# A change to a kernel

A Trainium2 kernel in raw Bass for eight cores. Each change is traced through the code before it is run; then its result is given, and at the end why.

## The inputs

From the reference program:

~~~python
kernel_name = 'mk_macaron_d1_jaxref_1024_f2a6c1'
def setup_inputs(seed: int = 0):
    np.random.seed(seed)
    _w = jnp.asarray
    def _L0_attn_setup():
        import jax, jax.numpy as jnp
        import numpy as np
        DIM = 1024
        HEADS = 16
        KDIM = DIM // 2
        VDIM = DIM
        DK = KDIM // HEADS
        DV = VDIM // HEADS
        LOW = 16
        NORMALIZER = 16.0
        EPS = 1e-05
        B, T = (2, 4096)
        def _gla_scan(q, k, v, gk):
            scale = DK ** (-0.5)
            def step(h, inp):
                qt, kt, vt, gt = inp
                h = h * jnp.exp(gt)[..., None] + kt[..., None] * vt[..., None, :]
                ot = jnp.einsum('bhk,bhkv->bhv', qt * scale, h)
                return (h, ot)
            h0 = jnp.zeros((q.shape[0], HEADS, DK, DV), q.dtype)
            xs = tuple((jnp.moveaxis(a, 1, 0) for a in (q, k, v, gk)))
            _, o = jax.lax.scan(step, h0, xs)
            return jnp.moveaxis(o, 0, 1)
        key = jax.random.key(seed)
        ks = jax.random.split(key, 9)
        def lin(k, sh, fan_in):
            return jax.random.normal(k, sh, jnp.float32) * fan_in ** (-0.5)
        return {'x': jax.random.normal(ks[0], (B, T, DIM), jnp.float32), 'Wq': lin(ks[1], (DIM, KDIM), DIM), 'Wk': lin(ks[2], (DIM, KDIM), DIM), 'Wv': lin(ks[3], (DIM, VDIM), DIM), 'Wgk1': lin(ks[4], (DIM, LOW), DIM), 'Wgk2': lin(ks[5], (LOW, KDIM), LOW), 'bgk2': jnp.zeros((KDIM,), jnp.float32), 'Wg': lin(ks[6], (DIM, VDIM), DIM), 'gnw': jnp.ones((DV,), jnp.float32), 'Wo': lin(ks[7], (VDIM, DIM), VDIM)}
    _L0_attn_in = _L0_attn_setup()
    def _L0_ffn_setup():
        import jax, jax.numpy as jnp
        import numpy as np
        INT8_MAX = 127.0
        def _absmax_scale(x, axes):
            amax = jnp.max(jnp.abs(x), axis=axes, keepdims=True)
            return jnp.maximum(amax, 1e-12) / INT8_MAX
        key = jax.random.key(seed)
        k1, k2 = jax.random.split(key)
        lhs = jax.random.normal(k1, (4, 8192, 1024), dtype=jnp.float32)
        rhs = jax.random.normal(k2, (1024, 1024), dtype=jnp.float32)
        return {'lhs': lhs, 'rhs': rhs}
    _L0_ffn_in = _L0_ffn_setup()
    _d = {
        "L0_attn_x": _L0_attn_in["x"],
        "L0_attn_Wq": _L0_attn_in["Wq"],
        "L0_attn_Wk": _L0_attn_in["Wk"],
        "L0_attn_Wv": _L0_attn_in["Wv"],
        "L0_attn_Wgk1": _L0_attn_in["Wgk1"],
        "L0_attn_Wgk2": _L0_attn_in["Wgk2"],
        "L0_attn_bgk2": _L0_attn_in["bgk2"],
        "L0_attn_Wg": _L0_attn_in["Wg"],
        "L0_attn_gnw": _L0_attn_in["gnw"],
        "L0_attn_Wo": _L0_attn_in["Wo"],
        "L0_ffn_rhs": _L0_ffn_in["rhs"],
    }
    _x0 = _d["L0_attn_x"]
    _d["L0_attn_x"] = jax.random.normal(jax.random.fold_in(jax.random.key(seed), 1), (1, 16384, 1024), dtype=_x0.dtype)
    del _x0
    return _d
~~~

## The kernel

This version passes the check below. Parts that the changes do not touch are left out, as marked.

~~~python
import contextlib
import numpy as np
import concourse.bass as bass
import concourse.mybir as mybir
from concourse.bass_utils import run_bass_kernel_spmd
F32 = mybir.dt.float32
BF16 = mybir.dt.bfloat16
I32 = mybir.dt.int32
AF = mybir.ActivationFunctionType
ALU = mybir.AluOpType
AX = mybir.AxisListType
D = 1024
H = 16
DK = 32
DV = 64
KD = 512
LOW = 16
EPS = 1e-5
SCALE = DK ** -0.5
NORM = 16.0
ROUND = 12582912.0
GMIN = -40.0
class Signal:
    def __init__(self, sem, keys):
        self.sem = sem
# ... lines 26 to 30 left out
def build_program(ntm=16, ntp=6):
    NP, NM = ntp // 2, ntm // 2
    NR = NP + NM
# ... lines 34 to 37 left out
    wk_d = nc.dram_tensor("wk", [D, KD], F32, kind="ExternalInput")
    wv_d = nc.dram_tensor("wv", [D, D], F32, kind="ExternalInput")
    wgk1_d = nc.dram_tensor("wgk1", [D, LOW], F32, kind="ExternalInput")
    wgk2_d = nc.dram_tensor("wgk2", [LOW, KD], F32, kind="ExternalInput")
    bgk2_d = nc.dram_tensor("bgk2", [KD], F32, kind="ExternalInput")
    wg_d = nc.dram_tensor("wg", [D, D], F32, kind="ExternalInput")
    gnw_d = nc.dram_tensor("gnw", [DV], F32, kind="ExternalInput")
    wo_d = nc.dram_tensor("wo", [D, D], F32, kind="ExternalInput")
    wf_d = nc.dram_tensor("wf", [D, D], F32, kind="ExternalInput")
    x2_d = nc.dram_tensor("x2s", [ntm * 128, D], F32)
    o_d = nc.dram_tensor("os", [ntm * 128, 2 * D], BF16)
# ... lines 49 to 51 left out
    sb = lambda name, cols, dt=F32: ctx.enter_context(nc.sbuf_tensor(name, [128, cols], dt))
    sem = lambda name: ctx.enter_context(nc.semaphore(name))
    WF = sb("WF", 8 * D, BF16)
    WQ = sb("WQ", 2 * 8 * KD, BF16)
    WK = sb("WK", 2 * 8 * KD, BF16)
    WV = sb("WV", 2 * 8 * D, BF16)
    WG = sb("WG", 2 * 8 * D, BF16)
    WG1 = sb("WG1", 8 * 2 * LOW, BF16)
    WG2 = sb("WG2", KD)
    BG = sb("BG", 4)
    GNP = sb("GNP", 1)
    ABC = sb("ABC", D)
# ... lines 64 to 70 stand in the diff
    SCR = sb("SCR", D)
    T1 = sb("T1", D, BF16)
    UQT = sb("UQT", 2 * D, BF16)
    UTH = sb("UTH", 8 * 256, BF16)
    UTL = sb("UTL", 8 * 256, BF16)
    ZS = sb("ZS", 256)
    BC = sb("BC", 4 * 256)
    EP = sb("EP", 4 * 256)
    QT = sb("QT", 4 * 256)
    KT = sb("KT", 4 * 256)
    KHN = sb("KHN", KD)
    VS = sb("VS", 2 * D)
    AM = sb("AM", 16 * 128)
    HS = sb("HS", 4 * DV)
    HBD = sb("HBD", 4 * 128)
    GS = sb("GS", 8 * 256)
    GT = sb("GT", 512)
    R0 = sb("R0", D)
    OFS = sb("OFS", 2 * D, BF16)
    BN = sb("BN", 24)
# ... lines 91 to 104 stand in the diff
    fronts = [(n, il) for n in range(NR) for il in range(2)]
    main = [(r, il) for r in range(NP, NR) for il in range(2)]
    halves = lambda keys: [k + (h,) for k in keys for h in range(2)]
    rounds = [(r,) for r in range(NR)]
# ... lines 109 to 112 left out
    def signal(name, keys):
        S[name] = Signal(sem(name), keys)
    for nm in ("t_uq", "t_u", "v_t1", "v_x2", "v_var2", "v_u", "v_ul", "a_uq", "a_istd2", "a_uh"):
        signal(nm, fronts)
    for nm in ("t_tk", "t_s", "v_h", "a_khn"):
        signal(nm, fronts[:-1])
    for nm in ("t_f1", "v_f1", "t_v", "a_v"):
        signal(nm, halves(fronts))
    for nm in ("t_z", "t_gk", "a_z", "a_abs", "a_l", "a_ep", "a_em", "v_m", "v_bc", "v_var", "a_istd"):
        signal(nm, rounds)
    for nm in ("t_q", "v_qt"):
        signal(nm, halves(mains))
    for nm in ("t_k", "v_kt"):
        signal(nm, halves(rounds))
# ... lines 127 to 157 stand in the diff
    def done(ins, name, *key):
        s = S[name]
        s.passed += 1
        assert s.when[key] == s.passed, (name, key)
        ins.then_inc(s.sem, 1)
# ... lines 163 to 166 left out
    unit_bank, unit_free, unit_ends = {}, {}, []
    def plan_unit(key, end):
        unit_bank[key] = len(unit_ends) % 2
        unit_free[key] = unit_ends[-2] if len(unit_ends) > 1 else None
        unit_ends.append(end)
    def plan_f1(n, il):
        for h in range(2):
            plan_unit(("f", n, il, h), ("v_f1", n, il, h))
    def plan_v(r, il, h):
        plan_unit(("v", r, il, h), ("a_v", r, il, h))
# ... lines 177 to 183 stand in the diff
            for h in range(2):
# ... lines 185 to 197 left out
    for t in range(ntm):
# ... lines 199 to 235 stand in the diff
                ins = e.matmul(ps, UQT[:, il * D + dt * 128:il * D + (dt + 1) * 128],
                               WF[:, dt * D + h * 512:dt * D + (h + 1) * 512], start=(dt == 0), stop=(dt == 7))
            done(ins, "t_f1", n, il, h)
# ... lines 239 to 260 stand in the diff
            for dt in range(8):
                c = lo * 8 * D + dt * D + h * 512
# ... lines 263 to 273 stand in the diff
                    dt = 4 * c + g
                    ins = e.matmul(bank(5)[g * 32:(g + 1) * 32, 0:256], WG1[:, dt * 32:(dt + 1) * 32],
                                   x[:, dt * 256:(dt + 1) * 256], start=(x is UTH and c == 0),
                                   stop=(x is UTL and c == 1), tile_position=(0, g * 32))
        done(ins, "t_z", r)
    def pe_gk(e, r):
        e.wait_ge(*at("a_z", r))
        if r > 0:
            e.wait_ge(*at("v_h", r - 1, 1))
# ... lines 283 to 286 left out
    def pe_qk(e, nm, w, r, u):
        ps = unit(e, nm, r, u)
        if nm == "k" and r == 0 and u == 0:
            e.wait_ge(*at("g_wk", 7))
        if nm == "q" and r == NP and u == 0:
            e.wait_ge(*at("g_lo", "wq", 7))
        for m in range(2):
            mc = 2 * u + m
            n = 0
            for lo, x in ((0, UTH), (0, UTL), (1, UTH)):
                for dt in range(8):
                    c = lo * 8 * KD + dt * KD + mc * 128
                    ins = e.matmul(ps[:, m * 256:(m + 1) * 256], w[:, c:c + 128], x[:, dt * 256:(dt + 1) * 256],
# ... lines 300 to 306 stand in the diff
            e.wait_ge(*at("g_lo", "wg", 7))
        for m in range(2):
            j = (2 * (u % 2) + m) * 2 + pr
            n = 0
            for lo, x in ((0, UTH), (0, UTL), (1, UTH)):
                for dt in range(8):
                    c = lo * 8 * D + dt * D + j * 128
# ... lines 314 to 326 stand in the diff
        done(ins, "t_tk", r, il)
    def pe_s(e, r, il):
# ... lines 329 to 331 left out
        if not is_main(r):
            if r > 0 and il == 0:
                e.wait_ge(*at("v_h", r - 1, 0))
        else:
            if il == 0 and r == NP:
                e.wait_ge(*at("v_h", r - 1, 1))
            if il == 1 and r + 1 < NR:
                e.wait_ge(*at("v_ul", r + 1, 0))
        for mc in range(4):
            for hh in range(4):
                h = mc * 4 + hh
                ins = e.matmul(bank(b)[hh * 32:(hh + 1) * 32, mc * DV:(mc + 1) * DV],
                               KHN[:, h * 32:(h + 1) * 32], VS[:, il * D + h * DV:il * D + (h + 1) * DV],
                               start=True, stop=True, tile_position=(0, hh * 32))
        done(ins, "t_s", r, il)
    def pe_a(e, r, il):
        e.wait_ge(*at("v_qt", r, 1))
# ... lines 349 to 355 stand in the diff
                cols = slice(mc * 256 + il * 128, mc * 256 + (il + 1) * 128)
                ins = e.matmul(bank(4 + hh)[:, mc * 128:(mc + 1) * 128], KT[rows, cols], QT[rows, cols],
                               start=True, stop=True, tile_position=(hh * 32, 0))
        done(ins, "t_a", r, il)
    def pe_o(e, r, il):
        e.wait_ge(*at("v_am", r, il))
        e.wait_ge(*at("a_v", r, il, 1))
        if il == 0:
            if r + 1 < NR:
                e.wait_ge(*at("a_khn", r, 1))
# ... lines 366 to 372 stand in the diff
                    h = mc * 4 + hh
                    e.matmul(bank(2 + pr)[par * 64:(par + 1) * 64, mc * 128:(mc + 1) * 128],
                             VS[:, il * D + h * DV:il * D + (h + 1) * DV],
# ... lines 376 to 378 left out
        for mc in range(4):
            for pr in range(2):
                rows = slice(pr * 64, (pr + 1) * 64)
                ins = e.matmul(bank(2 + pr)[:, mc * 128:(mc + 1) * 128], HBD[rows, mc * 128:(mc + 1) * 128],
                               QT[rows, mc * 256 + il * 128:mc * 256 + (il + 1) * 128],
                               start=False, stop=(mc == 3), tile_position=(pr * 64, 0), skip_group_check=True)
        done(ins, "t_o", r, il)
    def pe_ms(e, r, il):
        if il == 0:
# ... lines 388 to 406 stand in the diff
                for j in range(8):
                    b = xo + (j % 2) * 512 + (j // 2) * 128
# ... lines 409 to 417 stand in the diff
        done(ins, "t_uqb", t)
# ... lines 419 to 425 stand in the diff
            done(ins, "t_f2", t, h)
# ... lines 427 to 443 stand in the diff
            pe_v(e, r, 1, 1)
            if not is_main(r):
                pe_uq(e, r + 1, 0)
                pe_qk(e, "k", WK, r, 0)
# ... lines 448 to 472 left out
            pe_g(e, r, 1)
            pe_s(e, r, 0)
            if more:
                pe_tk(e, r, 1)
# ... lines 477 to 491 stand in the diff
            if t <= ntm:
# ... lines 493 to 497 left out
    def dve_setup(e):
        e.memset(HS[:, :], 0.0)
        e.memset(KHN[:, 0:128], 1.0)
# ... lines 501 to 558 stand in the diff
        e.bn_stats(BN[:, il * 12:il * 12 + 6], src[:, 0:512])
        e.bn_stats(BN[:, il * 12 + 6:il * 12 + 12], src[:, 512:1024])
        e.drain()
        return e.bn_aggr(MV[:, 2 * il:2 * il + 2], BN[:, il * 12:il * 12 + 12])
    def dve_stats(e, n):
        for il in range(2):
            dst = (YB, SCR)[il]
# ... lines 566 to 585 left out
        for il in range(2):
            y = (YB, SCR)[il]
            e.tensor_scalar(y[:, :], y[:, :], AA[:, il:il + 1], ROUND, ALU.mult, op1=ALU.add)
    def dve_magic(e, n, il):
        if il == 1:
            e.wait_ge(*at("t_uq", n, 0))
        elif n > 0:
            e.wait_ge(*at("t_uq", n - 1, 1))
        e.drain()
        done(e.tensor_scalar(T1[:, :], (YB, SCR)[il][:, :], -ROUND, None, ALU.add), "v_t1", n, il)
# ... lines 596 to 602 stand in the diff
        ins = e.scalar_tensor_tensor(row(il), R0[:, :], SL[:, il:il + 1], row(il), ALU.mult, ALU.add)
# ... lines 604 to 611 left out
    def dve_ul(e, n, il):
        e.wait_ge(*at("a_uh", n, il))
        cols = lambda u: u[:, :].rearrange("p (c x) -> p c x", x=256)[:, :, il * 128:(il + 1) * 128]
        ps = PS[2 + il][:, :].rearrange("p (c x) -> p c x", x=128)
        done(e.tensor_tensor(cols(UTL), ps, cols(UTH), ALU.subtract), "v_ul", n, il)
# ... lines 617 to 659 left out
        done(e.tensor_tensor(hs, hs, last.broadcast_to([128, 4, DV]), ALU.mult), "v_h", r, il)
# ... lines 661 to 664 left out
    def dve_gs(e, r, u):
# ... lines 666 to 688 stand in the diff
            ps = bank(h) if t % 2 == 0 else bank(6 + h)
            done(e.tensor_tensor(x[:, c], x[:, c], ps, ALU.add), "v_x3", t, h)
# ... lines 691 to 718 left out
            done(e.tensor_tensor(R0[:, c], bank(2 + h), ABC[:, c], ALU.mult), "v_f2", t, h)
        e.drain()
        done(e.scalar_tensor_tensor(x, R0[:, :], STB[:, 8 + t % 4:9 + t % 4], x, ALU.mult, ALU.add), "v_y", t)
    def vector_body(e):
        dve_setup(e)
        for il in range(2):
            dve_apply(e, 0, il)
        for il in range(2):
# ... lines 727 to 737 stand in the diff
                dve_magic(e, r + 1, 0)
            if r > NP:
# ... lines 740 to 768 left out
            dve_gs(e, r, 0)
            dve_gc(e, r, 1)
            dve_h(e, r, 0)
            dve_gs(e, r, 1)
# ... lines 773 to 787 stand in the diff
            if t < ntm:
# ... lines 789 to 791 left out
    def act_istd(e, n):
        e.wait_ge(*at("v_var", n))
        e.activation(LNV, MV[:, 1:4:2], AF.Ln, bias=EPS)
        e.drain()
        done(e.activation(IST, LNV, AF.Exp, scale=-0.5), "a_istd", n)
# ... lines 797 to 801 left out
    def act_uq(e, n, il):
        e.wait_ge(*at("t_uq", n, il))
        done(e.copy(UQT[:, il * D:(il + 1) * D], bank(6 + il).bitcast(BF16)), "a_uq", n, il)
    def act_uh(e, n, il):
        e.wait_ge(*at("t_u", n, il))
        done(e.copy(UTH[:, :].rearrange("p (c x) -> p c x", x=256)[:, :, il * 128:(il + 1) * 128],
                    PS[2 + il][:, :].rearrange("p (c x) -> p c x", x=128)), "a_uh", n, il)
# ... lines 809 to 845 left out
    def act_sq(e, r, il):
# ... lines 847 to 849 left out
        e.drain()
# ... lines 851 to 864 stand in the diff
        n = (r - NP) * 2 + il
        e.wait_ge(*((d_o, 16 * n) if n > 0 else (d_gwo, 32 * 8)))
        done(e.copy(OFS[:, 0:D], R0[:, :]), "a_ofh", r, il)
    def act_istdb(e, t):
        e.wait_ge(*at("v_varb", t))
        i = t % 2
        e.activation(STB[:, 4 + i:5 + i], MV[:, 2 * i + 1:2 * i + 2], AF.Ln, bias=EPS)
        e.drain()
        done(e.activation(STB[:, 2 + i:3 + i], STB[:, 4 + i:5 + i], AF.Exp, scale=-0.5), "a_istdb", t)
# ... lines 874 to 907 stand in the diff
            act_uh(e, 0, il)
        for r in range(NR):
            more = r + 1 < NR
            act_v(e, r, 0, 0)
            if r > NP:
# ... lines 913 to 918 stand in the diff
                act_ofh(e, r - 1, 1)
# ... lines 920 to 940 left out
            if more:
                act_khn(e, r, 1)
            act_sg(e, r, 1)
            act_g(e, r, 2)
# ... lines 945 to 959 stand in the diff
                act_istdb(e, t)
            if t <= ntm:
                act_uqb(e, t - 1)
    def gpsimd_body(e):
        e.iota(ST[:, 1:2].bitcast(I32), [[0, 1]], channel_multiplier=1)
# ... lines 965 to 979 stand in the diff
            w, c = todo[i]
            ncol = KD if w == "wq" else D
            if i >= 4:
                e.wait_ge(*at("g_lo", *todo[i - 4]))
            e.dma_start(STG[i % 4][:, 0:ncol], dram[w][c * 128:(c + 1) * 128, :]).then_inc(d_gst[i % 4], 16)
        for i in range(3):
            load(i)
        for i, (w, c) in enumerate(todo):
# ... lines 988 to 998 left out
            else:
                dst = WQ if w == "wq" else WG
# ... lines 1001 to 1009 left out
        for r in range(NP - 1, NR):
            for il in range(2):
                if (r, il) == (NP - 1, 0) or (r, il) == (NR - 1, 1):
                    continue
                e.wait_ge(*at("v_h", r, il))
                if is_main(r):
                    e.wait_ge(*at("t_o", r, il))
                src = HS[:, :].rearrange("p (c x) -> p c x", x=DV)
                dst = HBD[:, :].rearrange("p (c y x) -> p c y x", y=2, x=DV)
# ... lines 1019 to 1021 left out
    def x_load(e, n, il):
        if n > 0:
            e.wait_ge(*at("v_u", n - 1, il))
            if is_main(n - 1):
                e.wait_ge(d_x2[il], 16 * (n - NP))
        e.dma_start(row(il), x_d[(2 * n + il) * 128:(2 * n + il + 1) * 128, :]).then_inc(d_x[il], 16)
    def x_spill(e, n, il):
        t = (n - NP) * 2 + il
        e.wait_ge(*at("v_x2", n, il))
        e.dma_start(x2_d[t * 128:(t + 1) * 128, :], row(il)).then_inc(d_x2[il], 16)
    def o_store(e, r, il):
# ... lines 1033 to 1058 stand in the diff
                    x_spill(e, n, il)
            if n + 1 < NR:
                for il in range(2):
                    x_load(e, n + 1, il)
# ... lines 1063 to 1065 left out
        e.wait_ge(*at("t_v", NR - 1, 1, 1))
        e.wait_ge(d_gwo, 32 * 8)
        for c in range(8):
            e.dma_start(WV[:, c * D:(c + 1) * D], woh_d[c * 128:(c + 1) * 128, :]).then_inc(d_wo, 16)
# ... lines 1070 to 1083 stand in the diff
        block.tensor(tensor_body)
        block.vector(vector_body)
# ... lines 1086 to 1092 left out
def kernel(L0_attn_x, L0_attn_Wq, L0_attn_Wk, L0_attn_Wv, L0_attn_Wgk1,
# ... lines 1094 to 1102 left out
    ws = {
# ... lines 1104 to 1107 left out
    ws = {k: np.ascontiguousarray(np.asarray(v, dtype=np.float32))
# ... lines 1109 to 1116 left out
~~~

## The check

Each version is built for the chip and then run in the instruction-level simulator with its race detector on. The run must end, and the outputs must be finite and agree with the reference within bounds. A version can fail by a data race, a semaphore race, a deadlock, NaN or inf, wrong values, a read of memory that it has not written, or a refusal by the build. The simulator fills memory that was never written with NaN and refuses most reads of bytes that still belong to an earlier tile.

## Change 1, to the kernel above

~~~diff
--- before.py
+++ after.py
@@ -64,7 +64,8 @@
     IDF = sb("IDF", 128)
     IDB = sb("IDB", 128, BF16)
     MASK = sb("MASK", 128, BF16)
-    ONESB = sb("ONESB", 128)
+    MEAN = sb("MEAN", 32)
+    BACK = sb("BACK", 128)
     PAR = sb("PAR", 2)
     XS = sb("XS", 2 * D)
     YB = sb("YB", D)
@@ -91,14 +92,16 @@
     MV = sb("MV", 4)
     ST = sb("ST", 16)
     STB = sb("STB", 16)
+    AMC = sb("AMC", 64)
     AMX8, RS8, SL8 = sb("AMX8", 8), sb("RS8", 8), sb("SL8", 8)
     PS = [ctx.enter_context(nc.psum_tensor(f"PS{i}", [128, 1024], F32)) for i in range(4)]
     def bank(i, n=1):
         return PS[i // 2][:, (i % 2) * 512:(i % 2 + n) * 512]
     WFS = WG[:, :].bitcast(F32)
-    WKS = WQ[:, :].bitcast(F32)
     STG = [AM[:, 0:D], AM[:, D:2 * D], GS[:, 0:D], GS[:, D:2 * D]]
-    ABX, DG = KT, QT
+    WVS = STG + [WQ[:, c * 2 * D:(c + 1) * 2 * D].bitcast(F32) for c in range(4)]
+    WKS = [STG[c // 2][:, (c % 2) * KD:(c % 2 + 1) * KD] for c in range(8)]
+    DG, DGS = QT, VS
     W1S = BC[:, 0:8 * LOW]
     OT = [WQ[:, i * 2 * D:(i + 1) * 2 * D] for i in range(4)]
     X2 = [WK[:, i * 2 * D:(i + 1) * 2 * D].bitcast(F32) for i in range(4)]
@@ -127,31 +130,38 @@
     for nm in ("t_a", "t_o", "v_am", "a_ofh", "v_ofl"):
         signal(nm, main)
     signal("g_hbd", [(NP - 1, 1)] + main[:-1])
-    for nm in ("a_sq", "t_ms", "a_ms", "a_rs", "v_of"):
+    for nm in ("a_sq", "a_rb", "v_or", "v_of"):
         signal(nm, halves(main))
+    for nm in ("t_ms", "a_rs", "t_rb"):
+        signal(nm, main)
     for nm in ("t_g", "a_g", "v_gc", "a_sg"):
         signal(nm, units)
     for nm in ("t_wo", "v_x3", "t_f2", "v_f2"):
         signal(nm, halves(tiles))
     for nm in ("v_varb", "a_istdb", "v_t1b", "t_uqb", "a_uqb", "v_y"):
         signal(nm, tiles)
-    for nm in ("g_const", "v_const", "t_abt", "v_dg", "t_bc", "a_rsb", "v_wf"):
+    for nm in ("g_const", "v_const", "v_w1", "v_sl", "v_dg", "t_rsb", "a_dgs", "t_abc", "a_abc"):
         signal(nm, [()])
     chunks8 = [(c,) for c in range(8)]
-    for nm in ("a_wvh", "v_wvl", "g_wkh", "g_wk", "v_wfm"):
+    A_ROUND = (0, 2, 4, 6)
+    for nm in ("a_wvh", "g_wvl", "g_wkh", "g_wk", "v_wfm"):
         signal(nm, chunks8)
+    signal("t_wft", chunks8)
+    signal("v_wft", chunks8)
+    signal("a_wfm", [(c,) for c in A_ROUND])
+    signal("a_wfr", [(c,) for c in A_ROUND])
+    signal("v_wfr", [(c,) for c in range(8) if c not in A_ROUND])
     signal("g_hi", [(w, c) for w in ("wq", "wg", "wo") for c in range(8)])
     signal("g_lo", [(w, c) for w in ("wq", "wg", "wo") for c in range(8)])
     signal("g_sc", chunks8)
-    signal("a_abw", chunks8)
-    signal("v_abw", chunks8[1:])
     d_x, d_x2 = [sem("d_x0"), sem("d_x1")], [sem("d_x20"), sem("d_x21")]
     d_wf = [sem(f"d_wf{c}") for c in range(8)]
     d_wk = [sem(f"d_wk{c}") for c in range(2)]
-    d_st = [sem(f"d_st{c}") for c in range(4)]
+    d_wv = [sem(f"d_wv{c}") for c in range(8)]
     d_gst = [sem(f"d_gst{c}") for c in range(4)]
     d_small, d_gwo, d_wo, d_o = sem("d_small"), sem("d_gwo"), sem("d_wo"), sem("d_o")
-    d_b = [sem(f"d_b{i}") for i in range(4)]
+    d_bo = [sem(f"d_bo{i}") for i in range(4)]
+    d_bx = [sem(f"d_bx{i}") for i in range(4)]
     d_y = [sem(f"d_y{i}") for i in range(4)]
     def at(name, *key):
         return S[name].sem, S[name].when[key]
@@ -177,7 +187,6 @@
     def plan_k(r, u):
         plan_unit(("k", r, u), ("v_kt", r, u))
     plan_f1(0, 0)
-    plan_f1(0, 1)
     for r in range(NR):
         more = r + 1 < NR
         for il in range(2):
@@ -199,37 +208,51 @@
         if t % 2 == 0:
             for h in range(2):
                 plan_unit(("w", t, h), ("v_x3", t, h))
+    def f1_bank(n, il, h):
+        return bank(2 + h) if (n, il) == (0, 1) else bank(unit_bank["f", n, il, h])
     def unit(e, *key):
         if unit_free[key] is not None:
             e.wait_ge(*at(*unit_free[key]))
         return bank(unit_bank[key])
     def pe_setup(e):
         e.wait_ge(*at("v_const"))
-        e.wait_ge(*at("v_abw", 7))
-        for j in range(8):
-            ins = e.transpose(bank(4 + j // 4)[:, (j % 4) * 128:(j % 4 + 1) * 128],
-                              ABX[:, j * 128:(j + 1) * 128], IDF[:, :])
-        done(ins, "t_abt")
+        for c in range(8):
+            e.wait_ge(d_wf[c], 16)
+            if c >= 2:
+                e.wait_ge(*at("v_wft", c - 2))
+            for j in range(8):
+                ins = e.transpose(bank(2 * (c % 2) + j // 4)[:, (j % 4) * 128:(j % 4 + 1) * 128],
+                                  WFS[:, c * D + j * 128:c * D + (j + 1) * 128], IDF[:, :])
+            done(ins, "t_wft", c)
         e.wait_ge(*at("v_dg"))
-        for i, src in enumerate((DG, ABX)):
-            for h in range(2):
-                ins = e.matmul(bank(4 + 2 * i + h), KHN[:, 0:128], src[:, h * 512:(h + 1) * 512],
-                               start=True, stop=True)
-        done(ins, "t_bc")
+        for h in range(2):
+            ins = e.matmul(bank(4 + h), KHN[:, 0:128], DG[:, h * 512:(h + 1) * 512], start=True, stop=True)
+        done(ins, "t_rsb")
+        pe_uq(e, 0, 0)
+        pe_uq(e, 0, 1)
+        e.wait_ge(*at("a_dgs"))
+        e.wait_ge(*at("a_uq", 0, 1))
+        for h in range(2):
+            ins = e.matmul(bank(6 + h), KHN[:, 0:128], DGS[:, h * 512:(h + 1) * 512], start=True, stop=True)
+        done(ins, "t_abc")
+        for dt in range(8):
+            e.wait_ge(*at("a_wfr" if dt in A_ROUND else "v_wfr", dt))
+            for il in range(2):
+                for h in range(2):
+                    ins = e.matmul(f1_bank(0, il, h), UQT[:, il * D + dt * 128:il * D + (dt + 1) * 128],
+                                   WF[:, dt * D + h * 512:dt * D + (h + 1) * 512], start=(dt == 0), stop=(dt == 7))
+                    if dt == 7:
+                        done(ins, "t_f1", 0, il, h)
     def pe_uq(e, n, il):
         e.wait_ge(*at("v_t1", n, il))
         if n > NP + 1:
-            e.wait_ge(*at("a_ms", n - 2, 1, 1))
-        elif n == 0:
-            e.wait_ge(*at("a_rsb"))
+            e.wait_ge(*at("a_rb", n - 2, 1, 1))
         for dt in range(8):
             ins = e.transpose(bank(6 + il).bitcast(BF16)[:, dt * 128:(dt + 1) * 128],
                               T1[:, dt * 128:(dt + 1) * 128], IDB[:, :])
         done(ins, "t_uq", n, il)
     def pe_f1(e, n, il):
         e.wait_ge(*at("a_uq", n, il))
-        if n == 0:
-            e.wait_ge(*at("v_wf"))
         for h in range(2):
             ps = unit(e, "f", n, il, h)
             for dt in range(8):
@@ -239,22 +262,19 @@
     def pe_u(e, n, il):
         e.wait_ge(*at("v_u", n, il))
         if n > NP:
-            if il == 0:
-                e.wait_ge(*at("v_am", n - 1, 1))
-            else:
-                e.wait_ge(*at("a_ms", n - 1, 0, 1))
-        elif n > 0 and il == 1:
-            e.wait_ge(*at("v_h", n - 1, 1))
+            e.wait_ge(*at("a_rb", n - 1, 0, il))
+        elif il == 1:
+            e.wait_ge(*(at("v_h", n - 1, 1) if n > 0 else at("a_abc")))
         src = (YB, SCR)[il]
         for dt in range(8):
             ins = e.transpose(bank(4 + 2 * il + dt // 4)[:, (dt % 4) * 128:(dt % 4 + 1) * 128],
                               src[:, dt * 128:(dt + 1) * 128], IDF[:, :])
         done(ins, "t_u", n, il)
-    def pe_v(e, r, il, h):
+    def pe_v(e, r, il, h, between=()):
         if h == 0:
             e.wait_ge(*at("v_ul", r, il))
         if r == 0 and il + h == 0:
-            e.wait_ge(*at("v_wvl", 7))
+            e.wait_ge(*at("g_wvl", 7))
         ps = unit(e, "v", r, il, h)
         n = 0
         for x, lo in ((UTH, 0), (UTH, 1), (UTL, 0)):
@@ -263,11 +283,16 @@
                 ins = e.matmul(ps, x[:, dt * 256 + il * 128:dt * 256 + (il + 1) * 128], WV[:, c:c + 512],
                                start=(n == 0), stop=(n == 23))
                 n += 1
+                for k, other in between:
+                    if k == n:
+                        other()
         done(ins, "t_v", r, il, h)
     def pe_z(e, r):
         e.wait_ge(*at("v_ul", r, 1))
+        if r > NP:
+            e.wait_ge(*at("a_rb", r - 1, 1, 0))
         if r == 0:
-            e.wait_ge(*at("v_const"))
+            e.wait_ge(*at("v_w1"))
         for x in (UTH, UTL):
             for c in range(2):
                 for g in range(4):
@@ -300,7 +325,7 @@
                                    start=(n == 0), stop=(n == 23))
                     n += 1
         done(ins, "t_" + nm, r, u)
-    def pe_g(e, r, u, between=None):
+    def pe_g(e, r, u, between=()):
         pr = u // 2
         ps = unit(e, "g", r, u)
         if r == NP and u == 0:
@@ -314,13 +339,14 @@
                     ins = e.matmul(ps[:, m * 256:(m + 1) * 256], WG[:, c:c + 128], x[:, dt * 256:(dt + 1) * 256],
                                    start=(n == 0), stop=(n == 23))
                     n += 1
-            if m == 0 and between is not None:
-                between()
+                    for k, other in between:
+                        if k == 24 * m + n:
+                            other()
         done(ins, "t_g", r, u)
     def pe_tk(e, r, il):
         e.wait_ge(*at("v_kt", r, 1))
         if r > NP and il == 0:
-            e.wait_ge(*at("v_of", r - 1, 1, 1))
+            e.wait_ge(*at("v_or", r - 1, 1, 1))
         for mc in range(4):
             ins = e.transpose(bank(2)[:, mc * 128:(mc + 1) * 128],
                               KT[:, mc * 256 + il * 128:mc * 256 + (il + 1) * 128], IDF[:, :])
@@ -349,7 +375,7 @@
         if il == 0:
             e.wait_ge(*at("v_m", r))
             if r + 1 == NR:
-                e.wait_ge(*at("a_ms", r - 1, 1, 1))
+                e.wait_ge(*at("a_rb", r - 1, 1, 1))
         for mc in range(4):
             for hh in range(4):
                 rows = slice(hh * 32, (hh + 1) * 32)
@@ -366,7 +392,7 @@
             e.wait_ge(*at("v_h", r, 0))
         for pr in range(2):
             if il == 1:
-                e.wait_ge(*at("v_of", r, 0, pr))
+                e.wait_ge(*at("v_or", r, 0, pr))
             for mc in range(4):
                 for par in range(2):
                     hh = pr * 2 + par
@@ -388,19 +414,30 @@
             e.wait_ge(*at("v_am", r, 1))
         elif r + 1 < NR:
             e.wait_ge(*at("v_ul", r + 1, 1))
-        for pr in range(2):
-            e.wait_ge(*at("a_sq", r, il, pr))
-            ins = e.matmul(bank(6 + pr), ONESB[:, :], R0[:, pr * 512:(pr + 1) * 512], start=True, stop=True)
-            done(ins, "t_ms", r, il, pr)
-    def pe_wo(e, t):
-        e.wait_ge(d_b[t % 4], 32 * (t // 4 + 1))
+        for g in range(4):
+            if g % 2 == 0:
+                e.wait_ge(*at("a_sq", r, il, g // 2))
+            ins = e.matmul(bank(6)[g * 32:(g + 1) * 32, 0:256], MEAN[:, :], R0[:, g * 256:(g + 1) * 256],
+                           start=True, stop=True, tile_position=(0, g * 32))
+        done(ins, "t_ms", r, il)
+    def pe_rb(e, r, il):
+        e.wait_ge(*at("a_rs", r, il))
+        if il == 1 and r + 1 < NR:
+            e.wait_ge(*at("v_h", r, 1))
+        for g in range(4):
+            rows = slice(g * 32, (g + 1) * 32)
+            ins = e.matmul(bank(4 + g)[:, 0:256], BACK[rows, :], ZS[rows, :],
+                           start=True, stop=True, tile_position=(g * 32, 0))
+        done(ins, "t_rb", r, il)
+    def pe_wo(e, t, between=()):
+        e.wait_ge(d_bo[t % 4], 16 * (t // 4 + 1))
         if t == 0:
             e.wait_ge(d_wo, 32 * 8)
         for h in range(2):
             if t % 2 == 0:
                 ps = unit(e, "w", t, h)
             else:
-                e.wait_ge(*(at("v_x3", t - 2, h) if t > 2 else at("a_ms", NR - 1, 1, h)))
+                e.wait_ge(*(at("v_x3", t - 2, h) if t > 2 else at("a_rb", NR - 1, 1, 1)))
                 ps = bank(6 + h)
             n = 0
             for xo, lo in ((0, 0), (0, 1), (D, 0)):
@@ -409,9 +446,14 @@
                     c = lo * 8 * D + j * D + h * 512
                     ins = e.matmul(ps, OT[t % 4][:, b:b + 128], WV[:, c:c + 512], start=(n == 0), stop=(n == 23))
                     n += 1
+                    for k, other in between:
+                        if k == 24 * h + n:
+                            other()
             done(ins, "t_wo", t, h)
     def pe_uqb(e, t):
         e.wait_ge(*at("v_t1b", t))
+        if t < 2:
+            e.wait_ge(*at("a_rb", NR - 1, 1, 1))
         for dt in range(8):
             ins = e.transpose(bank(4 + t % 2).bitcast(BF16)[:, dt * 128:(dt + 1) * 128],
                               T1[:, dt * 128:(dt + 1) * 128], IDB[:, :])
@@ -419,7 +461,7 @@
     def pe_f2(e, t):
         e.wait_ge(*at("a_uqb", t))
         for h in range(2):
-            e.wait_ge(*(at("v_f2", t - 1, h) if t > 0 else at("v_of", NR - 1, 1, h)))
+            e.wait_ge(*(at("v_f2", t - 1, h) if t > 0 else at("v_or", NR - 1, 1, h)))
             for dt in range(8):
                 ins = e.matmul(bank(2 + h), UQT[:, (t % 2) * D + dt * 128:(t % 2) * D + (dt + 1) * 128],
                                WF[:, dt * D + h * 512:dt * D + (h + 1) * 512], start=(dt == 0), stop=(dt == 7))
@@ -427,17 +469,13 @@
     def tensor_body(e):
         pe_setup(e)
         for il in range(2):
-            pe_uq(e, 0, il)
-        for il in range(2):
-            pe_f1(e, 0, il)
-        for il in range(2):
             pe_u(e, 0, il)
         for r in range(NR):
             more = r + 1 < NR
             pe_v(e, r, 0, 0)
             if r > NP:
                 pe_ms(e, r - 1, 1)
-            pe_v(e, r, 0, 1)
+            pe_v(e, r, 0, 1, between=((12, lambda: pe_rb(e, r - 1, 1)),) if r > NP else ())
             pe_z(e, r)
             pe_v(e, r, 1, 0)
             pe_gk(e, r)
@@ -477,15 +515,14 @@
             pe_g(e, r, 2)
             pe_o(e, r, 0)
             pe_a(e, r, 1)
-            pe_g(e, r, 3, between=lambda: pe_ms(e, r, 0))
+            pe_g(e, r, 3, between=((24, lambda: pe_ms(e, r, 0)), (40, lambda: pe_rb(e, r, 0))))
             if more:
                 for il in range(2):
                     pe_u(e, r + 1, il)
             pe_o(e, r, 1)
             if more:
                 pe_s(e, r, 1)
-        pe_wo(e, 0)
-        pe_ms(e, NR - 1, 1)
+        pe_wo(e, 0, between=((24, lambda: pe_ms(e, NR - 1, 1)), (34, lambda: pe_rb(e, NR - 1, 1))))
         for t in range(1, ntm + 2):
             if t < ntm:
                 pe_wo(e, t)
@@ -501,58 +538,51 @@
         for i in range(4):
             for c in range(2):
                 e.memset(PAR[i * 32:(i + 1) * 32, c:c + 1], 1.0 if i % 2 == c else 0.0)
-        for i in range(2):
-            for c in range(2):
-                e.memset(ONESB[i * 64:(i + 1) * 64, c * 64:(c + 1) * 64], 1.0 / DV if i == c else 0.0)
+        e.memset(MEAN[:, :], 0.0)
         e.wait_ge(*at("g_const"))
         colf, pidx = DG[:, 0:128].bitcast(I32), ST[:, 0:1]
         e.tensor_copy(pidx, ST[:, 1:2].bitcast(I32))
         e.drain()
         e.tensor_scalar(MASK[:, :], colf, pidx, None, ALU.is_ge)
         e.tensor_scalar(IDF[:, :], colf, pidx, None, ALU.is_equal)
-        e.tensor_scalar(IDB[:, :], colf, pidx, None, ALU.is_equal)
-        e.wait_ge(d_small, 16 * 22)
-        w1 = WG1[:, :].rearrange("p (c x) -> p c x", x=2 * LOW)
-        src = W1S.rearrange("p (c x) -> p c x", x=LOW)
-        e.tensor_copy(w1[:, :, 0:LOW], src)
-        e.drain()
-        done(e.tensor_tensor(w1[:, :, LOW:2 * LOW], src, w1[:, :, 0:LOW], ALU.subtract), "v_const")
+        done(e.tensor_scalar(IDB[:, :], colf, pidx, None, ALU.is_equal), "v_const")
+        e.drain()
+        for c in range(2):
+            e.memset(MEAN[c * 64:(c + 1) * 64, c:c + 1], 1.0 / DV)
+            for i in range(4):
+                rows = slice(i * 32, (i + 1) * 32)
+                e.tensor_copy(BACK[rows, c * 64:(c + 1) * 64],
+                              IDF[rows, i * 32 + c:i * 32 + c + 1].broadcast_to([32, 64]))
         dve_stats(e, 0)
-        for c in range(1, 8):
-            e.wait_ge(*at("a_abw", c))
-            if c > 1:
-                e.wait_ge(*at("v_abw", c - 1))
-            done(e.tensor_tensor(ABX[:, :], ABX[:, :], VS[:, (c % 2) * D:(c % 2 + 1) * D], ALU.max), "v_abw", c)
+        for c in range(8):
+            e.wait_ge(*at("t_wft", c))
+            done(e.tensor_reduce(AMC[:, c * 8:(c + 1) * 8], PS[c % 2][:, :].rearrange("p (n x) -> p n x", x=128),
+                                 AX.X, ALU.max, apply_absolute_value=True), "v_wft", c)
+        e.drain()
+        e.tensor_reduce(AMX8[:, :], AMC[:, :].rearrange("p (c n) -> p n c", n=8), AX.X, ALU.max)
+        e.drain()
+        e.tensor_scalar(SL8[:, :], AMX8[:, :], 1e-12, 1.0 / 127.0, ALU.max, op1=ALU.mult)
+        e.drain()
+        e.reciprocal(RS8[:, :], SL8[:, :])
+        done(e.tensor_scalar(AMX8[:, :], SL8[:, :], 0.5, None, ALU.mult), "v_sl")
+        e.drain()
+        done(e.tensor_tensor(DG[:, :].rearrange("p (j x) -> p j x", x=128),
+                             IDF[:, :].unsqueeze(1).broadcast_to([128, 8, 128]),
+                             RS8[:, :].unsqueeze(2).broadcast_to([128, 8, 128]), ALU.mult), "v_dg")
         dve_scales(e, 0)
-        e.wait_ge(*at("t_abt"))
-        e.drain()
-        e.tensor_reduce(AMX8[:, :], PS[2][:, :].rearrange("p (n x) -> p n x", x=128), AX.X, ALU.max,
-                        apply_absolute_value=True)
-        e.drain()
-        e.tensor_scalar(SL8[:, :], AMX8[:, :], 1e-12, 1.0 / 127.0, ALU.max, op1=ALU.mult)
-        e.drain()
-        e.reciprocal(RS8[:, :], SL8[:, :])
-        e.tensor_scalar(AMX8[:, :], SL8[:, :], 0.5, None, ALU.mult)
-        e.drain()
-        for j in range(8):
-            e.tensor_scalar(DG[:, j * 128:(j + 1) * 128], IDF[:, :], RS8[:, j:j + 1], None, ALU.mult)
-            ins = e.tensor_scalar(ABX[:, j * 128:(j + 1) * 128], IDF[:, :], AMX8[:, j:j + 1], None, ALU.mult)
-        done(ins, "v_dg")
         dve_magic(e, 0, 0)
-        e.wait_ge(*at("a_rsb"))
-        for c in range(8):
-            done(e.tensor_tensor(WFS[:, c * D:(c + 1) * D], WFS[:, c * D:(c + 1) * D], R0[:, :], ALU.mult),
-                 "v_wfm", c)
-        dve_magic(e, 0, 1)
-        for c in range(8):
-            e.wait_ge(*at("v_wfm", c))
-            ins = e.tensor_scalar(WF[:, c * D:(c + 1) * D], WFS[:, c * D:(c + 1) * D], ROUND, -ROUND,
-                                  ALU.add, op1=ALU.add)
-        done(ins, "v_wf")
-        for c in range(8):
-            e.wait_ge(*at("a_wvh", c))
-            done(e.tensor_tensor(WV[:, (8 + c) * D:(9 + c) * D], STG[c % 4], WV[:, c * D:(c + 1) * D],
-                                 ALU.subtract), "v_wvl", c)
+        e.wait_ge(*at("t_rsb"))
+        for c, back in ((0, None), (1, None), (2, 1), (3, None), (4, 3), (5, None), (6, 5), (7, None), (None, 7)):
+            if c == 2:
+                dve_magic(e, 0, 1)
+            if c is not None:
+                ws = WFS[:, c * D:(c + 1) * D]
+                done(e.tensor_tensor(ws, ws, PS[2][:, :], ALU.mult), "v_wfm", c)
+            if back is not None:
+                e.wait_ge(*at("v_wfm", back))
+                done(e.tensor_scalar(WF[:, back * D:(back + 1) * D], WFS[:, back * D:(back + 1) * D], ROUND, -ROUND,
+                                     ALU.add, op1=ALU.add), "v_wfr", back)
+        e.wait_ge(*at("a_abc"))
     def row(il):
         return XS[:, il * D:(il + 1) * D]
     def bn(e, src, il):
@@ -596,7 +626,7 @@
     def dve_apply(e, n, il):
         for h in range(2):
             e.wait_ge(*at("t_f1", n, il, h))
-            ps = bank(unit_bank["f", n, il, h])
+            ps = f1_bank(n, il, h)
             done(e.tensor_tensor(R0[:, h * 512:(h + 1) * 512], ps, ABC[:, h * 512:(h + 1) * 512], ALU.mult),
                  "v_f1", n, il, h)
         e.drain()
@@ -666,23 +696,23 @@
         e.wait_ge(*at("a_sg", r, u))
         g = GS[:, u * 512:(u + 1) * 512]
         e.tensor_tensor(g, g, GT[:, :], ALU.mult)
+    def dve_or(e, r, il):
+        for pr in range(2):
+            e.wait_ge(*at("a_rb", r, il, pr))
+            rs = R0[:, pr * 512:(pr + 1) * 512]
+            done(e.tensor_tensor(rs, rs, bank(2 + pr), ALU.mult), "v_or", r, il, pr)
     def dve_of(e, r, il):
         gs = GS[:, :].rearrange("p (j i t) -> p j i t", i=2, t=128)
+        e.drain()
         for pr in range(2):
-            if pr == 1 and il == 0:
-                dve_gs(e, r, 3)
-            e.wait_ge(*at("a_rs", r, il, pr))
-            e.drain()
-            rs = R0[:, pr * 512:(pr + 1) * 512]
-            e.tensor_tensor(rs.rearrange("p (j t) -> p j t", t=128), rs.rearrange("p (j t) -> p j t", t=128),
-                            gs[:, pr * 4:(pr + 1) * 4, il, :], ALU.mult)
-            e.drain()
-            done(e.tensor_tensor(rs, rs, bank(2 + pr), ALU.mult), "v_of", r, il, pr)
+            rs = R0[:, pr * 512:(pr + 1) * 512].rearrange("p (j t) -> p j t", t=128)
+            done(e.tensor_tensor(rs, rs, gs[:, pr * 4:(pr + 1) * 4, il, :], ALU.mult), "v_of", r, il, pr)
     def dve_ofl(e, r, il):
         e.wait_ge(*at("a_ofh", r, il))
         done(e.tensor_tensor(OFS[:, D:2 * D], R0[:, :], OFS[:, 0:D], ALU.subtract), "v_ofl", r, il)
     def dve_x3(e, t):
         x, y = X2[t % 4], (YB, SCR)[t % 2]
+        e.wait_ge(d_bx[t % 4], 16 * (t // 4 + 1))
         for h in range(2):
             e.wait_ge(*at("t_wo", t, h))
             c = slice(h * 512, (h + 1) * 512)
@@ -727,11 +757,18 @@
             dve_u(e, 0, il)
         for il in range(2):
             dve_ul(e, 0, il)
+        e.wait_ge(d_small, 16 * 22)
+        w1 = WG1[:, :].rearrange("p (c x) -> p c x", x=2 * LOW)
+        src = W1S.rearrange("p (c x) -> p c x", x=LOW)
+        e.tensor_copy(w1[:, :, 0:LOW], src)
+        e.drain()
+        done(e.tensor_tensor(w1[:, :, LOW:2 * LOW], src, w1[:, :, 0:LOW], ALU.subtract), "v_w1")
         for r in range(NR):
             more = r + 1 < NR
             if more:
                 dve_stats(e, r + 1)
             if r > NP:
+                dve_or(e, r - 1, 1)
                 dve_of(e, r - 1, 1)
             if more:
                 dve_scales(e, r + 1)
@@ -773,15 +810,19 @@
             dve_gc(e, r, 2)
             dve_gs(e, r, 2)
             dve_am(e, r, 1)
+            dve_or(e, r, 0)
             dve_gc(e, r, 3)
+            if more:
+                dve_ul(e, r + 1, 0)
+            dve_gs(e, r, 3)
             dve_of(e, r, 0)
             if more:
-                for il in range(2):
-                    dve_ul(e, r + 1, il)
+                dve_ul(e, r + 1, 1)
             dve_ofl(e, r, 0)
             if more:
                 dve_h(e, r, 1)
         dve_x3(e, 0)
+        dve_or(e, NR - 1, 1)
         dve_of(e, NR - 1, 1)
         dve_ofl(e, NR - 1, 1)
         for t in range(1, ntm + 2):
@@ -851,14 +892,15 @@
         for pr in range(2):
             done(e.activation(R0[:, pr * 512:(pr + 1) * 512], bank(2 + pr), AF.Square), "a_sq", r, il, pr)
     def act_rs(e, r, il):
+        e.wait_ge(*at("t_ms", r, il))
+        e.activation(ZS[:, :], bank(6)[:, 0:256], AF.Ln, bias=EPS)
+        e.drain()
+        done(e.activation(ZS[:, :], ZS[:, :], AF.Exp, scale=-0.5), "a_rs", r, il)
+    def act_rb(e, r, il):
+        e.wait_ge(*at("t_rb", r, il))
         for pr in range(2):
-            e.wait_ge(*at("t_ms", r, il, pr))
-            rs = R0[:, pr * 512:(pr + 1) * 512]
-            done(e.activation(rs, bank(6 + pr), AF.Ln, bias=EPS), "a_ms", r, il, pr)
-        e.drain()
-        for pr in range(2):
-            rs = R0[:, pr * 512:(pr + 1) * 512]
-            done(e.activation(rs, rs, AF.Exp, scale=-0.5), "a_rs", r, il, pr)
+            done(e.copy(R0[:, pr * 512:(pr + 1) * 512].rearrange("p (b x) -> p b x", x=256),
+                        PS[2 + pr][:, :].rearrange("p (b x) -> p b x", x=512)[:, :, 0:256]), "a_rb", r, il, pr)
     def act_ofh(e, r, il):
         for pr in range(2):
             e.wait_ge(*at("v_of", r, il, pr))
@@ -874,34 +916,35 @@
     def act_uqb(e, t):
         e.wait_ge(*at("t_uqb", t))
         done(e.copy(UQT[:, (t % 2) * D:(t % 2 + 1) * D], bank(4 + t % 2).bitcast(BF16)), "a_uqb", t)
+    def act_wvh(e, c):
+        e.wait_ge(d_wv[c], 16)
+        done(e.copy(WV[:, c * D:(c + 1) * D], WVS[c]), "a_wvh", c)
     def act_setup(e):
-        for c in range(8):
-            e.dma_start(W1S[:, c * LOW:(c + 1) * LOW], wgk1_d[c * 128:(c + 1) * 128, :]).then_inc(d_small, 16)
-        for c in range(8):
-            e.dma_start(WG2[c * LOW:(c + 1) * LOW, :], wgk2_d[:, :]).then_inc(d_small, 16)
+        for il in range(2):
+            x_load(e, 0, il)
+        act_istd(e, 0)
         for c in range(4):
-            e.dma_start(BG[:, c:c + 1], bgk2_d[c * 128:(c + 1) * 128].rearrange(
-                "(p o) -> p o", o=1)).then_inc(d_small, 16)
-        for h in range(2):
-            e.dma_start(GNP[h * 64:(h + 1) * 64, 0:1], gnw_d[:].rearrange("(p o) -> p o", o=1)).then_inc(
-                d_small, 16)
-        act_istd(e, 0)
-        for c in range(8):
-            e.wait_ge(d_wf[c], 16)
-            if c > 2:
-                e.wait_ge(*at("v_abw", c - 2))
-            dst = VS[:, (c % 2) * D:(c % 2 + 1) * D] if c > 0 else ABX[:, :]
-            done(e.activation(dst, WFS[:, c * D:(c + 1) * D], AF.Abs), "a_abw", c)
-        e.wait_ge(*at("t_bc"))
-        e.copy(R0[:, :], PS[2][:, :])
-        done(e.copy(ABC[:, :], PS[3][:, :]), "a_rsb")
-        for c in range(8):
-            e.wait_ge(d_st[c % 4], 16 * (c // 4 + 1))
-            done(e.copy(WV[:, c * D:(c + 1) * D], STG[c % 4]), "a_wvh", c)
+            act_wvh(e, c)
+        e.wait_ge(*at("v_sl"))
+        for j in range(8):
+            ins = e.activation(DGS[:, j * 128:(j + 1) * 128], IDF[:, :], AF.Identity, scale=AMX8[:, j:j + 1])
+        done(ins, "a_dgs")
+        act_uq(e, 0, 0)
+        act_uq(e, 0, 1)
+        for i, c in enumerate(A_ROUND):
+            ws = WFS[:, c * D:(c + 1) * D]
+            e.wait_ge(*at("v_wfm", c))
+            done(e.activation(ws, ws, AF.Copy, bias=ROUND), "a_wfm", c)
+            if i == 0:
+                e.wait_ge(*at("t_abc"))
+                done(e.copy(ABC[:, :], PS[3][:, :]), "a_abc")
+            else:
+                act_wvh(e, 3 + i)
+            e.wait_ge(*at("a_wfm", c))
+            done(e.activation(WF[:, c * D:(c + 1) * D], ws, AF.Copy, bias=-ROUND), "a_wfr", c)
+        act_wvh(e, 7)
     def scalar_body(e):
         act_setup(e)
-        for il in range(2):
-            act_uq(e, 0, il)
         for il in range(2):
             act_istd2(e, 0, il)
         for il in range(2):
@@ -913,6 +956,8 @@
                 act_rs(e, r - 1, 1)
             if more:
                 act_istd(e, r + 1)
+            if r > NP:
+                act_rb(e, r - 1, 1)
             act_v(e, r, 0, 1)
             act_z(e, r)
             if r > NP:
@@ -945,15 +990,18 @@
             act_sg(e, r, 2)
             act_sq(e, r, 0)
             act_rs(e, r, 0)
+            act_rb(e, r, 0)
             act_g(e, r, 3)
+            if more:
+                act_uh(e, r + 1, 0)
             act_sg(e, r, 3)
             if more:
-                for il in range(2):
-                    act_uh(e, r + 1, il)
+                act_uh(e, r + 1, 1)
             act_ofh(e, r, 0)
             act_sq(e, r, 1)
         act_istdb(e, 0)
         act_rs(e, NR - 1, 1)
+        act_rb(e, NR - 1, 1)
         act_ofh(e, NR - 1, 1)
         for t in range(1, ntm + 2):
             if t < ntm:
@@ -965,15 +1013,19 @@
         e.iota(DG[:, 0:128].bitcast(I32), [[1, 128]], channel_multiplier=0)
         done(e.drain(), "g_const")
         for c in range(8):
+            e.wait_ge(*at("a_wvh", c))
+            done(e.tensor_tensor(WV[:, (8 + c) * D:(9 + c) * D], WVS[c], WV[:, c * D:(c + 1) * D],
+                                 ALU.subtract), "g_wvl", c)
+        for c in range(8):
             e.wait_ge(d_wk[c // 4], 16 * 4)
-            done(e.tensor_copy(WK[:, c * KD:(c + 1) * KD], WKS[:, c * KD:(c + 1) * KD]), "g_wkh", c)
+            done(e.tensor_copy(WK[:, c * KD:(c + 1) * KD], WKS[c]), "g_wkh", c)
         for c in range(8):
             e.wait_ge(*at("g_wkh", c))
-            done(e.tensor_tensor(WK[:, (8 + c) * KD:(9 + c) * KD], WKS[:, c * KD:(c + 1) * KD],
-                                 WK[:, c * KD:(c + 1) * KD], ALU.subtract), "g_wk", c)
+            done(e.tensor_tensor(WK[:, (8 + c) * KD:(9 + c) * KD], WKS[c], WK[:, c * KD:(c + 1) * KD],
+                                 ALU.subtract), "g_wk", c)
         e.wait_ge(*at("g_wk", 7))
-        e.wait_ge(*at("v_wvl", 7))
-        e.wait_ge(*at("v_wf"))
+        e.wait_ge(*at("v_wfr", 7))
+        e.wait_ge(*at("a_wfr", A_ROUND[-1]))
         todo = [(w, c) for w in ("wq", "wg", "wo") for c in range(8)]
         dram = {"wq": wq_d, "wg": wg_d, "wo": wo_d}
         def load(i):
@@ -1033,26 +1085,35 @@
         t = (r - NP) * 2 + il
         e.wait_ge(*at("v_ofl", r, il))
         e.dma_start(o_d[t * 128:(t + 1) * 128, :], OFS[:, :]).then_inc(d_o, 16)
-    def b_load(e, t):
-        s = t % 4
+    def b_load_o(e, t):
         if t >= 4:
             e.wait_ge(*at("t_wo", t - 4, 1))
-            e.wait_ge(d_y[s], 16 * (t // 4))
         e.wait_ge(d_o, 16 * (t + 1))
+        e.dma_start(OT[t % 4], o_d[t * 128:(t + 1) * 128, :]).then_inc(d_bo[t % 4], 16)
+    def b_load_x(e, t):
+        if t >= 4:
+            e.wait_ge(d_y[t % 4], 16 * (t // 4))
         e.wait_ge(d_x2[t % 2], 16 * (t // 2 + 1))
-        e.dma_start(OT[s], o_d[t * 128:(t + 1) * 128, :]).then_inc(d_b[s], 16)
-        e.dma_start(X2[s], x2_d[t * 128:(t + 1) * 128, :]).then_inc(d_b[s], 16)
+        e.dma_start(X2[t % 4], x2_d[t * 128:(t + 1) * 128, :]).then_inc(d_bx[t % 4], 16)
     def sync_body(e):
-        for il in range(2):
-            x_load(e, 0, il)
         for c in range(8):
             e.dma_start(WFS[:, c * D:(c + 1) * D], wf_d[c * 128:(c + 1) * 128, :]).then_inc(d_wf[c], 16)
         for c in range(8):
-            e.dma_start(WKS[:, c * KD:(c + 1) * KD], wk_d[c * 128:(c + 1) * 128, :]).then_inc(d_wk[c // 4], 16)
+            e.dma_start(WVS[c], wv_d[c * 128:(c + 1) * 128, :]).then_inc(d_wv[c], 16)
         for c in range(8):
-            if c >= 4:
-                e.wait_ge(*at("v_wvl", c - 4))
-            e.dma_start(STG[c % 4], wv_d[c * 128:(c + 1) * 128, :]).then_inc(d_st[c % 4], 16)
+            e.dma_start(W1S[:, c * LOW:(c + 1) * LOW], wgk1_d[c * 128:(c + 1) * 128, :]).then_inc(d_small, 16)
+        for c in range(8):
+            e.dma_start(WG2[c * LOW:(c + 1) * LOW, :], wgk2_d[:, :]).then_inc(d_small, 16)
+        for c in range(4):
+            e.dma_start(BG[:, c:c + 1], bgk2_d[c * 128:(c + 1) * 128].rearrange(
+                "(p o) -> p o", o=1)).then_inc(d_small, 16)
+        for h in range(2):
+            e.dma_start(GNP[h * 64:(h + 1) * 64, 0:1], gnw_d[:].rearrange("(p o) -> p o", o=1)).then_inc(
+                d_small, 16)
+        for c in range(8):
+            if c % 2 == 0:
+                e.wait_ge(*at("g_wvl", c // 2))
+            e.dma_start(WKS[c], wk_d[c * 128:(c + 1) * 128, :]).then_inc(d_wk[c // 4], 16)
         for n in range(NR):
             if is_main(n):
                 for il in range(2):
@@ -1070,14 +1131,17 @@
             e.dma_start(WV[:, (8 + c) * D:(9 + c) * D], wol_d[c * 128:(c + 1) * 128, :]).then_inc(d_wo, 16)
         e.wait_ge(*at("t_k", NR - 1, 1))
         for t in range(4):
-            b_load(e, t)
+            b_load_o(e, t)
+            b_load_x(e, t)
         for il in range(2):
             o_store(e, NR - 1, il)
         for t in range(ntm):
+            if t + 4 < ntm:
+                b_load_o(e, t + 4)
             e.wait_ge(*at("v_y", t))
             e.dma_start(y_d[t * 128:(t + 1) * 128, :], X2[t % 4]).then_inc(d_y[t % 4], 16)
             if t + 4 < ntm:
-                b_load(e, t + 4)
+                b_load_x(e, t + 4)
         for s in range(4):
             e.wait_ge(d_y[s], 16 * (ntm // 4))
     with nc.Block("all") as block:
~~~

### Trace

1. Hunks in diff order.
- Buffers: ONESB becomes MEAN [128,32] and BACK [128,128]; AMC [128,64] is new. This adds 384 bytes per partition. WVS and WKS are re-aliased over AM, GS and WQ; DG=QT, DGS=VS.
- Signals: a_rb, v_or and t_rb are added; t_ms and a_rs become one per (r,il); the setup signals are renamed; d_b splits into d_bo and d_bx.
- PE setup: wf is transposed on PE into banks 0-3, row-scale broadcast goes to banks 4-5, column-scale to 6-7, and the first f1 is interleaved over banks 0-3.
- pe_uq, pe_u, pe_tk, pe_a, pe_o: their waits move to a_rb and v_or; pe_z gains a wait for a_rb.
- pe_v, pe_g, pe_wo: `between` becomes a list of (k, call).
- pe_ms writes four quadrants of bank 6; the new pe_rb writes banks 4-7.
- tensor_body tail: pe_ms and pe_rb of (NR-1,1) move inside pe_wo(0).
- DVE: setup is rewritten, dve_of is split into dve_or and dve_of, dve_ul is reordered.
- ACT: setup is rewritten; act_rs goes through ZS; act_rb is new, and the tail gains act_rb.
- GpSimd makes wv's low half; Sync's loads are reordered and b_load is split.

2. Setup maxima. PE for c=0..7 writes PS[c%2] after `v_wft, c - 2`; DVE reduces PS[c%2] into AMC[:, c*8:...]. At c=0 and 1 there is no wait and the banks are fresh; c=2 waits for v_wft 0; c=7 waits for v_wft 5. Does f1 overwrite banks 0-3 too early? PE waits v_dg, which DVE signals after all eight reduces. Closed.

3. Setup order across engines. DVE does dve_magic(0,0), then v_wfm 0 and 1, then dve_magic(0,1), which waits t_uq(0,0). PE issues t_rsb before pe_uq(0,0), so DVE's t_rsb wait is met. ACT does a_dgs after v_sl, then act_uq(0,0) and (0,1), then rounds chunks 0,2,4,6. PE's t_abc needs a_dgs and a_uq(0,1), both earlier on ACT than `wait_ge(*at("t_abc"))`. No cycle. Done order of t_f1 at dt=7 is (0,0,0),(0,0,1),(0,1,0),(0,1,1), which matches halves(fronts). a_wvh runs 0..3, then 4,5,6 and 7.

4. Staging reuse. WKS[c] lies in STG[c//2], and its load waits g_wvl c//2 at even c; a GpSimd subtraction that signals g_wvl follows a_wvh for that chunk, so both readers are finished. WQ's staging is first rewritten by GpSimd, after its own g_wvl work and the g_wk waits. Closed.

5. New reduction values. MEAN column c is 1/64 on rows 64c..64c+63, so bank 6 row 32g+c holds the mean for column group g, and the other rows hold 0. Ln(0+EPS) is finite. BACK row 32i+c is one across columns 64c..64c+63, so bank 4+g gets ZS[32g+c] on that half. act_rb's view takes columns 0:256 of both banks of PS[2+pr] and lands them at R0 group 2pr+b. Row tiles of pe_rb write four different banks, which the Trainium skill's PSUM page requires of different row tiles that access PSUM at the same time. Values are right.

6. Is ZS overwritten while PE needs it? ACT does act_rs(r-1,1), act_istd, act_rb(r-1,1), act_v, act_z. act_rb waits t_rb, so PE has read ZS before act_z writes it. act_rs(r,0) waits t_ms, issued on PE after pe_gk(r). Closed.

7. Steady main round. In pe_g(r,3), k=24 is m=0,n=24 (pe_ms, waiting v_am(r,1) and a_sq(r,0)), and k=40 is m=1,n=16 (pe_rb, waiting a_rs(r,0)). ACT's order is act_sq(0), act_rs(0), act_rb(0), act_g(3): nothing there needs t_g(r,3) before act_rs. PE gets through. pe_u(r+1,il) then waits a_rb(r,0,il), which frees banks 4-5 or 6-7.

8. Start of round r > NP. PE runs pe_v(r,0,0), pe_ms(r-1,1), then pe_v(r,0,1) with pe_rb at n=12. ACT runs act_v(r,0,0), act_rs(r-1,1), act_istd(r+1), act_rb(r-1,1), act_v(r,0,1). act_rs precedes act_v(r,0,1), so PE's wait at n=12 does not hang on the unfinished t_v(r,0,1). pe_z waits a_rb(r-1,1,0), which frees bank 5.

9. The tail. Old PE order: `pe_wo(e, 0)` entire, then pe_ms. New: `pe_wo(e, 0, between=((24, lambda: pe_ms(e, NR - 1, 1)), (34, lambda: pe_rb(e, NR - 1, 1))))`. With `if k == 24 * h + n`, 24 is h=0,n=24 and 34 is h=1,n=10. So is everything that pe_rb waits for free of t_wo(0,1)? pe_rb begins with `e.wait_ge(*at("a_rs", r, il))`, here a_rs(NR-1,1).

10. ACT's tail reads `act_sq(e, r, 1)`, `act_istdb(e, 0)`, `act_rs(e, NR - 1, 1)`, `act_rb(...)`. act_istdb(0) begins with `e.wait_ge(*at("v_varb", t))` for t=0. ACT reaches act_rs only after v_varb(0).

11. DVE's tail reads `dve_x3(e, 0)`, `dve_or(e, NR - 1, 1)`, and so on. dve_x3(0) loops h=0,1 with `e.wait_ge(*at("t_wo", t, h))` before adding each half into x. The line that signals v_varb is left out. It is a per-tile signal of the variance that act_istdb turns into MV's inverse deviation for tile t; dve_x3(0) is the first tile work on DVE, so the signal comes in or after it, behind both t_wo waits on that in-order queue.

12. t_wo(0,1) is attached to `ins` after the whole h=1 loop, the matmul with n=23, issued after the call at count 10. PE sits at count 10 of h=1.
 The ring is: PE waits a_rs(NR-1,1); ACT waits v_varb(0) before act_rs; DVE waits t_wo(0,1); t_wo(0,1) is behind PE's wait. Each queue issues in order, so no schedule opens it. The former order was safe because both t_wo increments preceded pe_ms on PE.

13. Does the first call matter as well? pe_ms at count 24 waits a_sq(NR-1,1), which ACT signals before act_istdb(0). It passes, so the hang is exactly at pe_rb.

14. Remaining places. Sync's `b_load_o(e, t + 4)` waits t_wo(t,1) and d_o before v_y(t); t_wo(t) does not need y's store, so that adds no ring. dve_x3 waits d_bx at 16*(t//4+1), one sem per slot. pe_uqb waits a_rb(NR-1,1,1) only for t<2, covering banks 4 and 5. No earlier data race was found in the printed lines.

15. Forecast: the run gets through setup and all rounds, then stops for ever in the first output tile, PE, ACT and DVE waiting in a ring. It is certain on every schedule, and no earlier fault was found.

Verdict before the run: it deadlocks (chance of passing: 3 in 100).

### Result

The version deadlocked.

~~~text
DeadlockException: Deadlock detected!
simulate(): machine quiescent with 5 timeline(s) still parked — deadlock:
  Core 0: PE waits for ACT, ACT waits for DVE, DVE waits for PE.
  Core 0: PE is stuck at I-7268 (EventSemaphore, just before kernel.py:429): a_rs (Sem144) is 15 and must be >= 16. ACT I-11733 (Activation, kernel.py:898) would add 1, but comes 7 instructions after I-11726, where ACT is stuck.
  Core 0: ACT is stuck at I-11726 (EventSemaphore, just before kernel.py:913): v_varb (Sem154) is 0 and must be >= 1. DVE I-10113 (TensorScalarPtr, kernel.py:724) would add 1, but comes 8 instructions after I-10105, where DVE is stuck; 15 more instructions would add to it.
  Core 0: DVE is stuck at I-10105 (EventSemaphore, just before kernel.py:720): t_wo (Sem150) is 1 and must be >= 2. PE I-7286 (Matmult, kernel.py:447) would add 1, but comes 18 instructions after I-7268, where PE is stuck; 30 more instructions would add to it.
  Core 0: SP is stuck at I-12343 (EventSemaphore, just before kernel.py:1087): v_ofl (Sem137) is 15 and must be >= 16. DVE I-10137 (TensorTensor, kernel.py:712) would add 1, but comes 32 instructions after I-10105, where DVE is stuck.
  Core 0: PL is stuck at I-12467 (EventSemaphore, just after kernel.py:1072): barrier_Pool_Activation_PE_DVE_SP_gather (Sem96) is 0 and must be >= 4. ACT I-12458 (Drain, just after kernel.py:918) would add 1, but comes 108 instructions after I-11726, where ACT is stuck; 3 more instructions would add to it.
~~~

## Trying a fix

Step 12 found this ring: PE lacks a_rs 16 (has 15), ACT lacks v_varb 1 (has 0), DVE lacks t_wo 2 (has 1). SP and PL only follow. Since act_rs and act_rb need nothing of the first tile, moving act_istdb(0) behind them keeps the new interleaving.

~~~diff
--- before.py
+++ after.py
@@ -1000,7 +1000,7 @@
             act_ofh(e, r, 0)
             act_sq(e, r, 1)
-        act_istdb(e, 0)
         act_rs(e, NR - 1, 1)
         act_rb(e, NR - 1, 1)
+        act_istdb(e, 0)
         act_ofh(e, NR - 1, 1)
         for t in range(1, ntm + 2):
~~~

ACT gives a_rs after t_ms, PE passes pe_rb and finishes t_wo(0,1), and DVE reaches v_varb. ACT's act_rb needs only t_rb, so no wait points back. Counts and space are unchanged, and act_istdb shares no printed buffer with the two calls. The remaining risk is a race or a wrong value in the output phase, which the deadlock hid and which rests partly on left-out lines. Chance of passing: 87 in 100.

The patched version passed the check.

The run confirms that the ring is gone and that no second fault stops the simulated run; the patched version was not run on a chip. The patch cures the fault and keeps both `between` calls. It gives up only `act_istdb(e, 0)` running ahead of `act_rs` and `act_rb`. "Need nothing of the first tile" is too wide: `t_ms` comes from the call at k=24, behind that tile's h=0 matmuls.

## Why change 1 failed

The rule is that of in-order queues: an increment attached to a PE matmul cannot come before a wait that stands ahead of it on PE. The ACT order also stands in the passing kernel. There `pe_wo(e, 0)` ended before `pe_ms(e, NR - 1, 1)`, so both `t_wo` increments preceded any PE wait on ACT's tail. A chip would hang too, by the code; not run on a chip.

The trace in hindsight. Steps 9 to 12 decided it, and they hold.

Step 1 is wrong in a name, without effect on the forecast: what it calls the row-scale broadcast to banks 4-5 is `RS8`, the reciprocals of the same per-column scales whose halves go to banks 6-7. Its tail line also lets `pe_rb` move, though that call is new.

Step 11 inferred the place of the `v_varb` increment from left-out lines; the message settles it, 8 instructions after DVE's wait.

To carry over. When a call that waits on another engine is moved or newly placed ahead of an increment on its own queue, follow that engine's queue back from the awaited increment, and check that none of its earlier waits needs, even through a third engine, the increment now delayed.
